# A change to a kernel

A Trainium2 kernel in Tile. Each change is traced through the code before it is run; then its result is given, and at the end why.

## The inputs

From the reference program:

~~~python
kernel_name = 'mk_adj_seq_d2_adj_512_4fa527'
~~~

The reference program's inputs, by name, type and shape:

~~~text
x: float32 [2708, 512]
adj: int32 [2708, 2708]
L0_gnn_Wq: float32 [512, 512]
L0_gnn_bq: float32 [512]
L0_gnn_Wk: float32 [512, 512]
L0_gnn_bk: float32 [512]
L0_gnn_Wv: float32 [512, 512]
L0_gnn_bv: float32 [512]
L0_gnn_Wo: float32 [512, 512]
L0_gnn_bo: float32 [512]
L0_gnn_W1: float32 [2048, 512]
L0_gnn_b1: float32 [2048]
L0_gnn_W2: float32 [512, 2048]
L0_gnn_b2: float32 [512]
L0_gnn_ln1_g: float32 [512]
L0_gnn_ln1_b: float32 [512]
L0_gnn_ln2_g: float32 [512]
L0_gnn_ln2_b: float32 [512]
L1_gnn_Wq: float32 [512, 512]
L1_gnn_bq: float32 [512]
L1_gnn_Wk: float32 [512, 512]
L1_gnn_bk: float32 [512]
L1_gnn_Wv: float32 [512, 512]
L1_gnn_bv: float32 [512]
L1_gnn_Wo: float32 [512, 512]
L1_gnn_bo: float32 [512]
L1_gnn_W1: float32 [2048, 512]
L1_gnn_b1: float32 [2048]
L1_gnn_W2: float32 [512, 2048]
L1_gnn_b2: float32 [512]
L1_gnn_ln1_g: float32 [512]
L1_gnn_ln1_b: float32 [512]
L1_gnn_ln2_g: float32 [512]
L1_gnn_ln2_b: float32 [512]
~~~

## The kernel

This version passes the check below. Parts that the changes do not touch are left out, as marked.

~~~python
from contextlib import ExitStack
import concourse.bass as bass
import concourse.tile as tile
from concourse import mybir
from concourse.masks import make_identity
from concourse._compat import with_exitstack
F32 = mybir.dt.float32
I32 = mybir.dt.int32
U16 = mybir.dt.uint16
BF16 = mybir.dt.bfloat16
AF = mybir.ActivationFunctionType
ALU = mybir.AluOpType
AX = mybir.AxisListType
PSUM = bass.MemoryType.PSUM
DRAM = bass.MemoryType.DRAM
P = 128
DM = 512
NH = 8
DK = DM // NH
FF = 2048
NC = DM // P
NP = NH // 2
NFC = FF // P
TB = 512
KB = 512
EPS = 1e-5
NEG = -1.0e9
LOWEST = -3.0e38
SAFE = 60.0
# ... lines 30 to 36 stand in the diff
KVB = 5
CXB = 3
AHEAD = 8
# ... lines 40 to 46 stand in the diff
@with_exitstack
def by_rows(ctx: ExitStack, tc: tile.TileContext, x, xT, adj, layers, out):
    nc = tc.nc
    N = x.shape[0]
    NT = (N + P - 1) // P
    NKB = (N + KB - 1) // KB
    blocks = [(b, min(TB, N - b)) for b in range(0, N, TB)]
    const = ctx.enter_context(tc.tile_pool(name="const", bufs=1))
    big = ctx.enter_context(tc.tile_pool(name="big", bufs=1))
    dram = ctx.enter_context(tc.tile_pool(name="dram", bufs=1, space=DRAM))
# ... lines 57 to 64 left out
    def chunked(ap):
        return ap.rearrange("(c p) n -> p c n", p=P)
# ... lines 67 to 70 left out
    def project(w, srcT):
        kT = big.tile([P, NP, N], F32, tag="kT", name="kT")
        v = big.tile([P, NT, DM], F32, tag="v", name="v")
        with tc.tile_pool(name="pw", bufs=1) as pw, tc.tile_pool(
            name="px", bufs=3
        ) as px, tc.tile_pool(name="pp", bufs=4, space=PSUM) as pp:
            xs = {}
            def load(i):
                b, bw = blocks[i]
                xs[i] = px.tile([P, NC, TB], F32, tag="xg", name="xg")
# ... lines 81 to 88 left out
            bq = pw.tile([P, NC], F32, name="bq")
            nc.sync.dma_start(out=bq, in_=w["bq"])
            bv = spread(pw, w["bv"], "bv")
            for i, (b, bw) in enumerate(blocks):
                if i + 1 < len(blocks):
                    load(i + 1)
                xg = xs.pop(i)
# ... lines 96 to 108 left out
                qs = px.tile([P, NC, TB], F32, tag="qs", name="qs", bufs=2)
# ... lines 110 to 136 left out
    def attend(kT, v):
        with tc.tile_pool(name="aq", bufs=2) as aq, tc.tile_pool(
            name="am", bufs=2
        ) as am, tc.tile_pool(name="asc", bufs=4) as asc, tc.tile_pool(
            name="apt", bufs=6
        ) as apt, tc.tile_pool(name="asm", bufs=4) as asm, tc.tile_pool(
            name="ps_s", bufs=2, space=PSUM
        ) as ps_s, tc.tile_pool(name="ps_t", bufs=2, space=PSUM) as ps_t, tc.tile_pool(
            name="ps_c", bufs=2, space=PSUM
        ) as ps_c:
            ready = {}
# ... lines 148 to 259 left out
            def finish(t, j, s, rb, ct):
                weigh(t, j, s, rb, ct)
                if j == NP - 1:
                    q0, r = t * P, min(P, N - t * P)
                    nc.gpsimd.dma_start(out=chunked(cT_d)[:, :, q0 : q0 + r], in_=ct[:, :, :r])
# ... lines 265 to 276 left out
    def feed_forward(w, src, dst, dstT):
        w1 = big.tile([P, NC, FF], F32, tag="kT", name="w1")
        w2 = big.tile([P, NFC, DM], F32, tag="v", name="w2")
        with tc.tile_pool(name="fw", bufs=1) as fw, tc.tile_pool(
            name="fx", bufs=2
        ) as fx, tc.tile_pool(name="fh", bufs=NFC) as fh, tc.tile_pool(
            name="fs", bufs=4
        ) as fs, tc.tile_pool(name="ps_o", bufs=2, space=PSUM) as ps_o, tc.tile_pool(
            name="ps_t", bufs=2, space=PSUM
        ) as ps_t, tc.tile_pool(name="ps_f", bufs=3, space=PSUM) as ps_f:
# ... lines 287 to 294 left out
            def load(i):
                b, bw = blocks[i]
                cg = fx.tile([P, NC, TB], F32, tag="cg", name="cg")
                nc.sync.dma_start(out=cg[:, :, :bw], in_=chunked(cT_d)[:, :, b : b + bw])
                xs = []
# ... lines 300 to 335 left out
            def after_attention(i):
                b, bw = blocks[i]
                cg, xs = inputs.pop(i)
                hs = []
# ... lines 340 to 355 left out
            def turn(i, hs):
                b, bw = blocks[i]
# ... lines 358 to 363 left out
            def hidden(i, hT):
                b, bw = blocks[i]
# ... lines 366 to 380 left out
            def finish(i, hs, fts):
                b, bw = blocks[i]
                oT = None
                if dstT is not None:
                    oT = fx.tile([P, NC, TB], F32, tag="cg", name="oT")
                for n, t0 in enumerate(range(0, bw, P)):
                    r = min(P, bw - t0)
                    ps = ps_o.tile([P, DM], F32, tag="po", name="po")
                    for f in range(NFC):
                        nc.tensor.matmul(
                            ps[:r],
                            fts[f][:, t0 : t0 + r],
                            w2[:, f, :],
                            start=(f == 0),
                            stop=(f == NFC - 1),
                        )
                    z = fs.tile([P, DM], F32, tag="z", name="z", bufs=3)
                    nc.vector.tensor_tensor(z[:r], ps[:r], hs[n][:r], ALU.add)
                    norm(z, r, g2, e2)
                    nc.gpsimd.dma_start(out=dst[b + t0 : b + t0 + r, :], in_=z[:r])
                    if oT is not None:
                        flip(z, r, oT, t0)
                if oT is not None:
                    nc.gpsimd.dma_start(out=chunked(dstT)[:, :, b : b + bw], in_=oT[:, :, :bw])
            hs = after_attention(0)
            hT = turn(0, hs)
            for i in range(len(blocks)):
                more = i + 1 < len(blocks)
# ... lines 409 to 415 left out
                if more:
                    hs = hs_next
    for n, w in enumerate(layers):
        last = n == len(layers) - 1
# ... lines 420 to 423 left out
def by_edges(ctx: ExitStack, tc: tile.TileContext, x, xT, adj, layers, out, good):
    nc = tc.nc
    N = x.shape[0]
    NT = (N + P - 1) // P
    LW = N - (NT - 1) * P
    NL = len(layers)
    assert len(CAPS) == NT and max(CAPS) < LIST
    by_hand = (
        mybir.EngineType.PE,
        mybir.EngineType.Activation,
        mybir.EngineType.SP,
    )
    ctx.enter_context(tc.manual_schedule(engines=set(by_hand)))
    const = ctx.enter_context(tc.tile_pool(name="const", bufs=1))
    dram = ctx.enter_context(tc.tile_pool(name="dram", bufs=1, space=DRAM))
    wts = ctx.enter_context(tc.tile_pool(name="wts", bufs=1))
    rows = ctx.enter_context(tc.tile_pool(name="rows", bufs=1))
    small = ctx.enter_context(tc.tile_pool(name="small", bufs=4))
    dn = ctx.enter_context(tc.tile_pool(name="dn", bufs=2))
    ps_a = ctx.enter_context(tc.tile_pool(name="ps_a", bufs=1, space=PSUM))
    ps_f = ctx.enter_context(tc.tile_pool(name="ps_f", bufs=3, space=PSUM))
    ps = ctx.enter_context(tc.tile_pool(name="ps", bufs=3, space=PSUM))
    own = {}
    all_made = []
    at = None
    ident = const.tile([P, P], F32, name="ident")
    make_identity(nc, ident)
    ones = const.tile([P, P], F32, name="ones")
    nc.gpsimd.memset(ones, 1.0)
    mhalf = const.tile([P, 1], F32, name="mhalf")
    nc.gpsimd.memset(mhalf, -0.5)
    idx = const.tile([P, NT, LIST], I32, name="idx")
    minus = const.tile([P, NT, LIST], F32, name="minus")
    ident_i = const.tile([P, NT], I32, name="ident_i")
# ... lines 458 to 460 left out
    q_d = [dram.tile([N, DM], F32, name=f"q_d{n}") for n in range(NL)]
# ... lines 462 to 464 left out
    def chunked(ap):
        return ap.rearrange("(c p) n -> p c n", p=P)
    def matrix(w, name, tag, by=None):
        src = chunked(w[name])
        t = wts.tile([P, src.shape[1], src.shape[2]], F32, tag=tag, name=tag)
        if by:
# ... lines 471 to 496 left out
    def project(xs, r, wm, name, other=False):
        o = (ps_f if other else ps).tile([P, DM], F32, tag="f" if other else "g", name=name)
        if r <= Q4:
            for c in range(NC):
                nc.tensor.matmul(
                    o[c * Q4 : c * Q4 + r], xs(c), wm[:, c, :], start=True, stop=True
                )
            return o
        for c in range(NC):
            nc.tensor.matmul(o[:r], xs(c), wm[:, c, :], start=(c == 0), stop=(c == NC - 1))
        return o
    def rest(o, r):
        return [o[q * Q4 : q * Q4 + r] for q in range(1, 4)] if r <= Q4 else []
    def plus_rest(to, o, r, scale=None):
        for part in rest(o, r):
            if scale is None:
                nc.vector.tensor_tensor(to, part, to, ALU.add)
            else:
                nc.vector.scalar_tensor_tensor(to, part, scale, to, ALU.mult, ALU.add)
    def finish(steps):
        for _ in steps:
            pass
    def column(w, name):
        t = small.tile([P, NC], F32, tag=name, name=name, bufs=1)
        nc.sync.dma_start(out=t, in_=w[name].rearrange("o (c p) -> p (o c)", p=P))
        return t
# ... lines 523 to 528 stand in the diff
        for code in codes:
            nc.gpsimd.iota(
                halves(code, U16, 0),
                [[1, N]],
                base=1,
# ... lines 534 to 547 stand in the diff
            [[P, NT], [1, 1]],
            base=0,
# ... lines 550 to 556 stand in the diff
            base=LIST,
# ... lines 558 to 564 stand in the diff
            [[1, P]],
            ALU.is_gt,
            0.0,
            base=0,
            channel_multiplier=-1,
        )
        new = dn.tile([P, NC, 2 * P], F32, tag="hT", name="new", bufs=1)
        new = new.rearrange("p c t -> p (c t)")[:, : NT * 32]
        new = new.rearrange("p (g c) -> p g c", c=32)
        nc.gpsimd.memset(new, 0.0)
        nc.gpsimd.dma_start(
            out=rec_d[: (NT - 1) * P, :].rearrange("(g p) c -> p g c", p=P),
            in_=new[:, : NT - 1, :],
        )
        nc.gpsimd.dma_start(out=rec_d[(NT - 1) * P :, :], in_=new[:LW, NT - 1, :])
        full = []
        def kept():
            t, tops = full.pop(0)
            nc.gpsimd.tensor_copy(eighth[: size(t), t, :], tops[: size(t), :, 7])
        def lists(t):
# ... lines 585 to 589 left out
            nc.gpsimd.tensor_tensor(
                aj[:r, q0 : q0 + r], aj[:r, q0 : q0 + r], diag[:r, :r], ALU.add
# ... lines 592 to 594 left out
            tops = pa.tile([P, len(parts), 8], F32, tag="tops", name="tops", bufs=3)
            for k, (m, mw) in enumerate(parts):
                nc.vector.max(out=tops[:r, k, :], in_=code[:r, m : m + mw])
            full.append((t, tops))
            left = tops.rearrange("p k e -> p (k e)")
            for k in range(0, LIST, 8):
                nc.vector.max(out=top[:r, t, k : k + 8], in_=left[:r])
                if k + 8 < LIST:
                    cb = pa.tile([P, len(parts) * 8], F32, tag="cb", name="cb")
                    nc.vector.match_replace(
                        out=cb[:r],
                        in_to_replace=top[:r, t, k : k + 8],
                        in_values=left[:r],
                        imm_value=0.0,
                    )
                    left = cb
# ... lines 611 to 630 stand in the diff
            nc.vector.memset(b2[:, :, 0, :], 0.0)
            for t in range(1, half):
# ... lines 633 to 639 stand in the diff
                b2[:, 1, :, :],
# ... lines 641 to 669 stand in the diff
                w = half * LIST
                nc.tensor.matmul(
                    pr[:, :w],
                    tri,
                    hot[:, ts, :].rearrange("p t e -> p (t e)"),
# ... lines 675 to 677 left out
                nc.tensor.matmul(
                    pr[:, :w],
                    ones,
                    before[:, ts, :].rearrange("p t e -> p (t e)"),
                    start=False,
                    stop=True,
                )
                nc.vector.tensor_tensor(
                    hot[:, ts, :].rearrange("p t e -> p (t e)"),
                    hot[:, ts, :].rearrange("p t e -> p (t e)"),
# ... lines 688 to 698 stand in the diff
                    out_offset=bass.IndirectOffsetOnAxis(ap=ranks[:r, t : t + 1], axis=0),
                    in_=rec[:r, t, :],
                    in_offset=None,
                    bounds_check=N - 1,
                    oob_is_err=False,
                )
# ... lines 705 to 710 stand in the diff
                    in_=rec_d[a * P : b * P, :].rearrange("(g p) c -> p g c", p=P),
# ... lines 712 to 719 stand in the diff
                        move.ins.name,
                        mybir.DependencyInfo(
                            mybir.DependencyClass.Sync, mybir.DependencyReason.DATA
# ... lines 723 to 756 stand in the diff
        next(halves)
        for c in range(NC):
            nc.sync.dma_start(out=wk[:, c, :], in_=chunked(w["Wk"])[:, c, :])
            if c == 0:
                cols = [given_column(w, "bk")]
        cols.append(given_column(w, "bq"))
        finish(halves)
        turning = turned_row(cols[0], "bk", 1.0)
        bk = next(turning)
# ... lines 766 to 853 stand in the diff
    def own_rows(g):
        r = size(g)
        xr = dn.tile([P, DM], F32, tag="row", name="xr", bufs=3)
        gather(xr[:r], x, ident_i[:r, g : g + 1])
        return xr
    def turned_own(g, xr):
        zT = dn.tile([P, NC, P], F32, tag="cT", name="zT", bufs=3)
        flip(xr, size(g), zT[:, :, : size(g)])
        return zT
    def own_query(g, zT, to, bq, wq):
        r = size(g)
        q = project(lambda c: zT[:, c, :r], r, wq, "q")
        nc.vector.scalar_tensor_tensor(to[:r], q[:r], DK**-0.5, bq[:r], ALU.mult, ALU.add)
        plus_rest(to[:r], q, r, DK**-0.5)
# ... lines 868 to 879 left out
    def checked():
        sc = at.tile([P, LIST, NH], F32, tag="sc", name="checks", bufs=2)
        sc = sc.rearrange("p s h -> p (s h)")
        longer, most, least = sc[:, :NT], sc[:, NT : NT + 1], sc[:, NT + 1 : NT + 3]
        nc.vector.memset(least, 0.0)
        for g in range(NT):
            nc.gpsimd.tensor_copy(longer[:, g : g + 1], minus[:, g, CAPS[g] : CAPS[g] + 1])
        nc.vector.tensor_reduce(most, longer, AX.X, ALU.max)
        nc.vector.tensor_scalar(flags[:, 1:2], most, 0.0, None, ALU.is_lt)
        nc.vector.tensor_reduce(least[:, 0:1], minus[:, : NT - 1, 0], AX.X, ALU.min)
        nc.vector.tensor_copy(least[:LW, 1:2], minus[:LW, NT - 1, 0:1])
        nc.vector.tensor_scalar(flags[:, 2:4], least, 0.0, None, ALU.is_equal)
    def fetch(n, to, table, g):
        r = size(g)
        if n == 0:
            gather(to[:r], table, ident_i[:r, g : g + 1])
        else:
            nc.sync.dma_start(out=to[:r], in_=table[g * P : g * P + r, :])
    def gather(to, table, s):
        return nc.gpsimd.indirect_dma_start(
            out=to,
            out_offset=None,
            in_=table[:, :],
            in_offset=bass.IndirectOffsetOnAxis(ap=s, axis=0),
            bounds_check=N - 1,
# ... lines 905 to 911 stand in the diff
            return None
        q = at.tile([P, DM], F32, tag="q", name="q", bufs=QB)
        fetch(n, q, q_d[n], g)
        return q
    def chunks_of(g):
        S = CAPS[g]
        k = (S + SLOTS - 1) // SLOTS
        cuts = [-(-S * i // k) for i in range(k + 1)]
        return [(g, a, b - a) for a, b in zip(cuts, cuts[1:])]
    class Tile:
        def __init__(self, g, q):
            self.g, self.r, self.q = g, size(g), q
            self.sc = at.tile([P, LIST, NH], F32, tag="sc", name="sc", bufs=2)
            self.p = at.tile([P, LIST, NH], F32, tag="p", name="p", bufs=2)
            self.acc = None
        def weights(self, kv, s0, c):
            r = self.r
            nc.vector.tensor_tensor(
                kv[:r, :c, :DM],
                kv[:r, :c, :DM],
# ... lines 932 to 940 left out
        def weigh(self, kv, s0, c):
# ... lines 942 to 949 left out
            to = self.acc[:r] if s0 == 0 else kv[:r, :, DM:]
# ... lines 951 to 990 left out
        def divided(self):
            r = self.r
            cx = at.tile([P, DM], F32, tag="cx", name="cx", bufs=CXB)
            for h in range(NH):
                hd = slice(h * DK, (h + 1) * DK)
# ... lines 996 to 999 left out
    places = []
    written = [[] for _ in range(NL)]
    def rows_of_keys(n):
        if n == NL - 1 and not places:
            places.extend([None] * KVB + ["wk", "wv"])
        elif n < NL - 1 and all_made and not places:
            places.extend([None] * KVB + ["wq"])
        tag = places[0] if places else None
        if places:
            places.append(places.pop(0))
        if tag is None:
            return at.tile([P, SLOTS, 2 * DM], F32, tag="kv", name="kv", bufs=KVB)
        kv = wts.tile([P, NC, DM], F32, tag=tag, name="kv")
# ... lines 1013 to 1020 stand in the diff
                for move in written[n]:
                    tc.add_manual_dep(
                        load.ins,
                        move.ins.name,
                        mybir.DependencyInfo(
# ... lines 1026 to 1029 left out
                written[n].clear()
            ready.append(kv)
            if len(ready) > EARLY:
                yield ready.pop(0)
        yield from ready
# ... lines 1035 to 1047 left out
    def flip(z, r, to, shift=None):
# ... lines 1049 to 1058 left out
    class Layer:
# ... lines 1060 to 1072 left out
        def load_w1(self, j, by=nc.sync):
# ... lines 1074 to 1078 left out
        def load_w2(self, j, by=nc.sync):
            t = wts.tile([P, 2, DM], F32, tag=f"w2_{j}", name="w2")
            by.dma_start(out=t, in_=chunked(self.w["W2"])[:, 2 * j : 2 * j + 2, :])
            self.w2.append(t)
        def load_second(self, part, temp, later=None):
# ... lines 1084 to 1100 left out
        def load_next(self):
            nxt = layers[self.n + 1]
# ... lines 1103 to 1105 left out
        def preloaded(self, tiles, temp):
            places = []
            for _ in range(2):
                both = at.tile([P, SLOTS, DM], F32, tag="acc", name="zTs", bufs=2)
                places += [both[:, i] for i in range(SLOTS)]
            places += [at.tile([P, DM], F32, tag="cx", name="zTs", bufs=CXB) for _ in range(CXB)]
            places.append(temp())
            places = [place.rearrange("p (c t) -> p c t", c=NC) for place in places]
            for g, place in zip(tiles, places):
                nc.sync.dma_start(out=place, in_=zT_d[self.n][g])
            return list(zip(tiles, places))
        def queries(self, tiles):
            zTs = []
            for i in range(len(tiles) + 1):
                while len(zTs) < min(i + 3, len(tiles)):
                    zT = dn.tile([P, NC, P], F32, tag="cT", name="zT", bufs=3)
# ... lines 1122 to 1128 left out
        def query(self, g, zT):
            r = size(g)
            q = project(lambda c: zT[:, c, :r], r, self.wq, "q")
            qs = dn.tile([P, DM], F32, tag="row", name="qs", bufs=3)
# ... lines 1133 to 1138 left out
        def kept(self):
            if self.due:
                g, qs = self.due
# ... lines 1142 to 1144 left out
        def attended(self, block, got):
            cTs, hs = [], []
            for g in block:
                r = size(g)
                cx = got.pop(g)
                cT = dn.tile([P, NC, P], F32, tag="cT", name="cT", bufs=3)
                flip(cx, r, cT[:, :, :r], self.bv)
                xb = dn.tile([P, DM], F32, tag="row", name="xb", bufs=3)
                fetch(self.n, xb, x if self.n == 0 else xb_d[self.n], g)
                cTs.append((g, r, cT, xb))
            yield
            for g, r, cT, xb in cTs:
                o = project(lambda c: cT[:, c, :r], r, self.wo, "o")
                h = dn.tile([P, DM], F32, tag="h", name="h", bufs=4)
                nc.vector.tensor_tensor(h[:r], o[:r], xb[:r], ALU.add)
                plus_rest(h[:r], o, r)
                if self.n == 0:
                    nc.vector.tensor_tensor(h[:r], h[:r], self.bo[:r], ALU.add)
                norm(h, r, self.g1, self.e1b2)
                hs.append(h)
                yield
            yield hs
        def turned(self, block, hs):
            hT = dn.tile([P, NC, 2 * P], F32, tag="hT", name="hT", bufs=1)
            c0 = 0
# ... lines 1170 to 1174 left out
        def feed_forward(self, block, hs, hT):
# ... lines 1176 to 1179 left out
            if apart:
                wide = [
                    at.tile([P, SLOTS, 2 * DM], F32, tag="kv", name="fts", bufs=KVB)
# ... lines 1183 to 1185 left out
            def second(f, only=None):
                c0 = 0
# ... lines 1188 to 1200 left out
            def quarters(f):
                c0 = 0
# ... lines 1203 to 1256 left out
        def keys_values(self, block, zs):
            n = self.n + 1
            kvs = at.tile([P, SLOTS, 2 * DM], F32, tag="kv", name="kvs", bufs=KVB)
            zTs = []
            for g, z in zip(block, zs):
                r = size(g)
                zT = dn.tile([P, NC, P], F32, tag="cT", name="zT", bufs=3)
                if r < P:
                    nc.gpsimd.memset(zT, 0.0)
                flip(z, r, zT[:, :, :r], self.nbo)
                zTs.append(zT)
            yield
            for i, (g, z, zT) in enumerate(zip(block, zs, zTs)):
                r = size(g)
                kv = kvs[:, i, :]
                k = project(lambda c: zT[:, c, :r], r, self.kv[0], "k")
                nc.vector.tensor_tensor(kv[:r, :DM], k[:r], self.bk[:r], ALU.add)
                plus_rest(kv[:r, :DM], k, r)
                v = project(lambda c: zT[:, c, :r], r, self.kv[1], "v")
                nc.scalar.copy(kv[:r, DM:], v[:r])
                plus_rest(kv[:r, DM:], v, r)
                nc.sync.dma_start(out=zT_d[n][g], in_=zT)
                nc.sync.dma_start(out=xb_d[n][g * P : g * P + r, :], in_=z[:r])
                yield
            for i, g in enumerate(block):
                r = size(g)
                written[n].append(
                    put(kv_d[n], ident_i[:r, g : g + 1], kvs[:r, i, :], f"kv{n}")
# ... lines 1285 to 1310 stand in the diff
                    while q is None:
                        q = asked(n, g)
# ... lines 1313 to 1320 stand in the diff
                done.append((t, kv, s0, c, last))
            else:
                done.append(None)
            t3, t2, t1 = done[-4:-1]
            if t1:
# ... lines 1326 to 1328 left out
            if t3 and t3[-1]:
                got[t3[0].g] = t3[0].divided()
            yield c / SLOTS if step else 0.2
        nc.vector.tensor_reduce(flags[:, 4 + n : 5 + n], peak, AX.X, ALU.max)
# ... lines 1333 to 1336 left out
    def advance(more):
        nonlocal credit
        credit = min(credit + more, 1.5)
        while credit > 0 and len(got) < CXB - 1:
            cost = next(ahead, None)
            if cost is None:
                break
            credit -= cost
    def through(k):
        while blocks[k][-1] not in got:
            next(ahead)
    got = {}
    ahead = attend(0, got)
    early, sums = {}, []
    def beside_keys(t):
        if t == NT - 5:
            now.load_first()
        if t > NT - 3:
# ... lines 1355 to 1384 stand in the diff
            streamed = now.queries(order[8 : 2 * AHEAD])
            got = {}
            ahead = attend(n, got)
            with tc.manual_schedule(engines={mybir.EngineType.DVE}):
                for _ in range(2):
                    now.query(*pool.pop(0))
                next(ahead)
                next(streamed)
                while pool:
                    advance(0.4)
                    now.query(*pool.pop(0))
                for i in range(2 * AHEAD - 10):
                    advance(0.4)
                    next(streamed)
                through(0)
                early[n] = now.attended(blocks[0], got)
                next(early[n])
                for _ in blocks[0]:
                    next(early[n])
                finish(streamed)
# ... lines 1405 to 1411 left out
        for k, block in enumerate(blocks):
            more = k + 1 < NB
# ... lines 1414 to 1416 left out
            for f, zs in enumerate(now.feed_forward(block, hs, hT)):
# ... lines 1418 to 1439 left out
                if not last:
# ... lines 1441 to 1443 left out
                    if (k, f) == (0, 13):
                        now.kv.append(matrix(nxt.w, "Wv", "wv", nc.scalar))
                    if (k, f) == (NB - 1, 0):
                        finish(ahead)
                        places.clear()
                        now.wq = matrix(nxt.w, "Wq", "wq")
                    if f == 1 and k in (1, 3):
                        i, name, scale = (1, "bk", 1.0) if k == 1 else (0, "bq", DK**-0.5)
                        turning = turned_row(now.cols[i], name, scale)
                        rows_of = now if k == 1 else nxt
                        setattr(rows_of, name, next(turning))
                    if f == 3 and k in (1, 3):
                        finish(turning)
                if not last and not more:
                    if f % 2:
                        nxt.load_w1(f // 2)
                        if f > 2:
                            nxt.load_w2(f // 2 - 1)
                    if f == 6:
                        nxt.load_first()
# ... lines 1464 to 1470 stand in the diff
            if more:
                hs = hs_next
        finish(ahead)
        if last:
            checked()
        else:
            nxt.wq = now.wq
# ... lines 1478 to 1484 stand in the diff
            now = nxt
    held = small.tile([P, 1], F32, tag="held", name="held", bufs=1)
    nc.vector.tensor_reduce(held, flags, AX.X, ALU.min)
    pr = ps.tile([P, DM], F32, tag="g", name="pr")
    nc.tensor.matmul(pr[:1, :1], ones[:, :1], held, start=True, stop=True)
    nc.vector.tensor_copy(good, pr[:1, :1])
def gnn_transformer(tc: tile.TileContext, x, xT, adj, layers, out):
    nc = tc.nc
    with tc.tile_pool(name="result", bufs=1) as result:
        good = result.tile([1, 1], F32, name="good")
        by_edges(tc, x, xT, adj, layers, out, good)
        redo = result.tile([1, 1], I32, name="redo")
        nc.vector.tensor_scalar(redo, good, P - 0.5, None, ALU.is_lt)
        again = nc.values_load(redo[0:1, 0:1], min_val=0, max_val=1)
        with tc.If(again > 0):
            by_rows(tc, x, xT, adj, layers, out)
_MATRICES = ("Wq", "Wk", "Wv", "Wo", "W1", "W2")
_COLUMNS = ("bq", "bk", "b1")
# ... lines 1503 to 1514 left out
        return nc.dram_tensor(name, a.shape, _mybir.dt.from_np(a.dtype), kind="ExternalInput").ap()
# ... lines 1516 to 1533 left out
~~~

## The check

Each version is built for the chip and then run in the instruction-level simulator with its race detector on. The run must end, and the outputs must be finite and agree with the reference within bounds. A version can fail by a data race, a semaphore race, a deadlock, NaN or inf, wrong values, a read of memory that it has not written, or a refusal by the build. The simulator fills memory that was never written with NaN and refuses most reads of bytes that still belong to an earlier tile. Tile gives a tile its slot at its first write; tiles of one tag take their slots in the order in which the code first writes them, while other ready work may be reordered; a deadlock over slots is found when the kernel is built.

## Change 1, to the kernel above

~~~diff
--- before.py
+++ after.py
@@ -30,7 +30,8 @@
 LIST = 24
 SEG = 247
 Q4 = 32
-CAPS = (22, 14, 13, 12, 12, 11, 11, 10, 10, 9, 9, 9, 9, 8, 8, 8, 7, 7, 7, 6, 5, 3)
+CAPS = (22, 14, 13, 12, 12, 11, 11, 10, 10, 9, 9, 9, 9, 8, 8, 8, 7, 7, 6, 5, 18, 3)
+FRESH, STAR = 20, 18
 SLOTS = 2
 QB = 3
 LAG = 3
@@ -40,7 +41,6 @@
 XB, XBS = 256, 11
 LEAD = 1.3
 QT = 6
-OWN = 13
 EARLY = 3
 FIRST = 5
 PACE = (0.62, 0.72)
@@ -523,6 +523,16 @@
     def size(g):
         return min(P, N - g * P)
     def lists_of(pa):
+        room = {}
+        def carve(where, words, *shape):
+            if where not in room:
+                t = wts.tile([P, NC, XB], F32, tag=where, name="lists")
+                room[where] = [t.rearrange("p c n -> p (c n)"), 0]
+            t, a = room[where]
+            room[where][1] = a + words
+            assert a + words <= NC * XB
+            t = t[:, a : a + words]
+            return t.rearrange("p (a b) -> p a b", b=shape[0]) if shape else t
         codes = [pa.tile([P, N], F32, tag=f"code{i}", name="code", bufs=1) for i in range(2)]
         def halves(code, kind, i):
             return code.bitcast(kind).rearrange("p (n two) -> p n two", two=2)[:, :, i]
@@ -534,14 +544,14 @@
                 channel_multiplier=0,
                 allow_small_or_imprecise_dtypes=True,
             )
-        diag = pa.tile([P, P], I32, tag="diag", name="diag", bufs=1)
+        diag = carve("w2_3", P).bitcast(I32)
         nc.gpsimd.tensor_copy(diag, ident)
         parts = [(m, min(SEG, N - m)) for m in range(0, N, SEG)]
-        eighth = pa.tile([P, NT, len(parts)], F32, tag="eighth", name="eighth", bufs=1)
+        eighth = carve("w2_3", NT * len(parts), len(parts))
         nc.gpsimd.memset(eighth[:, NT - 1, :], 0.0)
-        top = pa.tile([P, NT, LIST], F32, tag="top", name="top", bufs=1)
+        top = carve("w2_3", NT * LIST, LIST)
         nc.gpsimd.memset(top[:, NT - 1, :], 0.0)
-        rec = pa.tile([P, NT, 32], F32, tag="rec", name="rec", bufs=1)
+        rec = carve("w1_3", NT * 32, 32)
         nc.gpsimd.memset(rec, 0.0)
         nc.gpsimd.iota(
             rec[:, :, LIST : LIST + 1],
@@ -550,7 +560,7 @@
             channel_multiplier=1,
             allow_small_or_imprecise_dtypes=True,
         )
-        by = pa.tile([P, LIST], F32, tag="by", name="by", bufs=1)
+        by = carve("w1_3", LIST)
         nc.gpsimd.iota(
             by,
             [[-1, LIST]],
@@ -558,7 +568,7 @@
             channel_multiplier=0,
             allow_small_or_imprecise_dtypes=True,
         )
-        tri = pa.tile([P, P], F32, tag="tri", name="tri", bufs=1)
+        tri = carve("w1_4", P)
         nc.gpsimd.affine_select(
             tri,
             ones,
@@ -611,20 +621,25 @@
         def counted():
             while full:
                 kept()
-            big = lambda name: pa.tile([P, NT, LIST], F32, tag=name, name=name, bufs=1)
-            has = big("has")
+            has = carve("w1_4", NT * LIST, LIST)
             nc.vector.tensor_scalar(has, top, 0.5, None, ALU.is_gt)
             low = top.bitcast(U16).rearrange("p t (e two) -> p t e two", two=2)[:, :, :, 0]
-            count = pa.tile([P, NT], F32, tag="count", name="count", bufs=1)
+            count = carve("w1_3", NT)
             nc.vector.tensor_reduce(count, has, AX.X, ALU.add)
-            hot = big("hot")
+            nc.vector.tensor_tensor(rec[:, :, :LIST], has, low, ALU.mult)
+            hot = carve("w2_4", NT * LIST, LIST)
             nc.vector.tensor_tensor(
                 hot,
                 count.unsqueeze(2).to_broadcast([P, NT, LIST]),
                 by.unsqueeze(1).to_broadcast([P, NT, LIST]),
                 ALU.is_equal,
             )
-            before = big("before")
+            nc.vector.memset(hot[:, STAR, :], 0.0)
+            yield
+            nc.gpsimd.tensor_copy(ident_i[:, FRESH : FRESH + 1], rec[:, STAR, LIST : LIST + 1])
+            listed_as(slice(FRESH, FRESH + 1), rec[:, STAR : STAR + 1, :LIST])
+            most = carve("w1_3", 1)
+            before = has
             half = NT // 2
             halved = lambda big: big.rearrange("p (h t) e -> p h t e", h=2)
             b2, h2 = halved(before), halved(hot)
@@ -633,7 +648,7 @@
                 nc.vector.tensor_tensor(
                     b2[:, :, t, :], b2[:, :, t - 1, :], h2[:, :, t - 1, :], ALU.add
                 )
-            a2 = pa.tile([P, 2, LIST], F32, tag="sum0", name="sum0", bufs=1)
+            a2 = carve("w1_3", 2 * LIST, LIST)
             nc.vector.tensor_tensor(a2, b2[:, :, half - 1, :], h2[:, :, half - 1, :], ALU.add)
             nc.vector.tensor_tensor(
                 b2[:, 1, :, :],
@@ -641,29 +656,27 @@
                 a2[:, 0, :].unsqueeze(1).to_broadcast([P, half, LIST]),
                 ALU.add,
             )
-            a = pa.tile([P, LIST], F32, tag="sum1", name="sum1", bufs=1)
+            a = carve("w1_3", LIST)
             nc.vector.tensor_tensor(a, a2[:, 0, :], a2[:, 1, :], ALU.add)
-            run = pa.tile([P, LIST], F32, tag="run0", name="run0", bufs=1)
+            run = carve("w1_4", LIST)
             nc.vector.memset(run[:, 0:1], 0.0)
             nc.vector.tensor_copy(run[:, 1:], a[:, : LIST - 1])
-            step, k = 1, 1
+            step = 1
             while step < LIST:
-                nxt = pa.tile([P, LIST], F32, tag=f"run{k}", name=f"run{k}", bufs=1)
+                nxt = carve("w1_4", LIST)
                 nc.vector.tensor_copy(nxt[:, :step], run[:, :step])
                 nc.vector.tensor_tensor(
                     nxt[:, step:], run[:, step:], run[:, : LIST - step], ALU.add
                 )
-                run, step, k = nxt, 2 * step, k + 1
+                run, step = nxt, 2 * step
             nc.vector.tensor_tensor(
                 before, before, run.unsqueeze(1).to_broadcast([P, NT, LIST]), ALU.add
             )
-            most = pa.tile([P, 1], F32, tag="most", name="most", bufs=1)
             nc.vector.tensor_reduce(most, eighth, AX.XY, ALU.max)
             nc.vector.tensor_scalar(flags[:, 0:1], most, 0.5, None, ALU.is_le)
-            nc.vector.tensor_tensor(rec[:, :, :LIST], has, low, ALU.mult)
-            return hot, before, half
+            yield hot, before, half
         def ranked(hot, before, half):
-            at = pa.tile([P, NT], F32, tag="at", name="at", bufs=1)
+            places = carve("w1_3", NT)
             for h in range(2):
                 ts = slice(h * half, (h + 1) * half)
                 pr = ps_a.tile([P, DM], F32, tag=f"a{h}", name="pr")
@@ -688,11 +701,17 @@
                     pr[:, :w],
                     ALU.mult,
                 )
-                nc.vector.tensor_reduce(at[:, ts], hot[:, ts, :], AX.X, ALU.add)
-            ranks = pa.tile([P, NT], I32, tag="ranks", name="ranks", bufs=1)
-            nc.vector.tensor_copy(ranks, at)
+                nc.vector.tensor_reduce(places[:, ts], hot[:, ts, :], AX.X, ALU.add)
+            over = carve("w1_3", NT)
+            nc.vector.tensor_scalar(
+                over, places, FRESH * P - 0.5, float(P), ALU.is_gt, ALU.mult
+            )
+            ranks = carve("w1_3", NT).bitcast(I32)
+            nc.vector.tensor_tensor(ranks, places, over, ALU.add)
             moved = []
             for t in range(NT):
+                if t == STAR:
+                    continue
                 r = size(t)
                 move = nc.gpsimd.indirect_dma_start(
                     out=rec_d[:, :],
@@ -705,6 +724,7 @@
                 tc.declare_no_dep(move.ins, group="moved", reason="no two tokens have one rank")
                 tc.add_to_no_dep_group("moved", move.ins)
                 moved.append(move)
+                yield
             def back(a, b):
                 load = nc.gpsimd.dma_start(
                     out=new[:, a:b, :],
@@ -712,8 +732,9 @@
                 )
                 return load
             first, last = NT - FIRST, NT - 1
+            some = back(first, FRESH)
             rest = nc.gpsimd.dma_start(out=new[:LW, last, :], in_=rec_d[last * P :, :])
-            for load in (rest, back(first, last), back(0, first)):
+            for load in (some, rest, back(0, first)):
                 for move in moved:
                     tc.add_manual_dep(
                         load.ins,
@@ -723,34 +744,40 @@
                         ),
                         reason="every list is in its place",
                     )
-            nc.gpsimd.tensor_copy(ident_i[:, first:], new[:, first:, LIST])
-        def listed(start):
-            ts = slice(NT - FIRST, NT) if start else slice(0, NT - FIRST)
-            if not start:
-                nc.gpsimd.tensor_copy(ident_i[:, ts], new[:, ts, LIST])
-            some = new[:, ts, :LIST]
+            nc.gpsimd.tensor_copy(ident_i[:, first:FRESH], new[:, first:FRESH, LIST])
+        def listed_as(ts, some):
             nc.vector.tensor_scalar(idx[:, ts, :], some, 1.0, 1.0, ALU.max, ALU.subtract)
             nc.vector.tensor_scalar(minus[:, ts, :], some, 0.0, NEG, ALU.is_equal, ALU.mult)
+        def listed(start):
+            parts = [(NT - FIRST, FRESH)] if start else [(0, NT - FIRST), (FRESH + 1, NT)]
+            for a, b in parts:
+                ts = slice(a, b)
+                if not start:
+                    nc.gpsimd.tensor_copy(ident_i[:, ts], new[:, ts, LIST])
+                listed_as(ts, new[:, ts, :LIST])
         return lists, counted, ranked, listed
     def first(w, meanwhile):
+        nonlocal at
         xg = []
+        stream = [XBS - 1] + list(range(XBS - 1))
+        stream += stream[:-1]
         def load():
             i = len(xg)
-            b = i % XBS * XB
+            b = stream[i] * XB
             bw = min(XB, N - b)
             t = wts.tile([P, NC, XB], F32, tag=f"w1_{5 + i % 3}", name="xg")
             xg.append(t)
             step = bw if i else P
             for a in range(0, bw, step):
-                nc.sync.dma_start(
-                    out=t[:, :, a : a + step], in_=chunked(xT)[:, :, b + a : b + a + step]
-                )
+                e = min(a + step, bw)
+                nc.sync.dma_start(out=t[:, :, a:e], in_=chunked(xT)[:, :, b + a : b + e])
                 yield
         def tokens(t, again):
-            i, c0 = t * P // XB, t * P % XB
-            if c0 == 0 and len(xg) < 2 * XBS:
+            b, c0 = t * P // XB, t * P % XB
+            i = stream.index(b) + (XBS if again and b != stream[XBS - 1] else 0)
+            if c0 == 0 and i != XBS - 1 + again * XBS and len(xg) < len(stream):
                 finish(load())
-            xs = xg[i + again * XBS]
+            xs = xg[i]
             return lambda c: xs[:, c, c0 : c0 + size(t)]
         wk = wts.tile([P, NC, DM], F32, tag="wk", name="wk")
         halves = load()
@@ -766,88 +793,102 @@
         wv = matrix(w, "Wv", "wv")
         pa = tc.tile_pool(name="pa", bufs=2)
         lists, counted, ranked, listed = lists_of(pa.__enter__())
+        counts = counted()
         done, before = 0, None
-        for t in range(NT):
+        by_turns = ExitStack()
+        for i, t in enumerate([NT - 2, NT - 1] + list(range(NT - 2))):
             r = size(t)
+            if i == NT - 2:
+                by_turns.enter_context(tc.manual_schedule(engines={mybir.EngineType.DVE}))
+                next(counts)
             xs = tokens(t, 0)
-            kv = wts.tile([P, 2 * DM], F32, tag=f"w2_{5 + t % 3}", name="kvs")
+            kv = wts.tile([P, 2 * DM], F32, tag=f"w2_{5 + i % 3}", name="kvs")
             k = project(xs, r, wk, "k")
-            if t == 0:
+            if i == 0:
                 finish(turning)
             nc.vector.tensor_tensor(kv[:r, :DM], k[:r], bk[:r], ALU.add)
+            plus_rest(kv[:r, :DM], k, r)
             v = project(xs, r, wv, "v", other=True)
             nc.scalar.copy(kv[:r, DM:], v[:r])
+            plus_rest(kv[:r, DM:], v, r)
             if before:
                 nc.scalar.dma_start(**before)
-            if t == NT - 1:
-                counts = counted()
-            plus_rest(kv[:r, :DM], k, r)
-            plus_rest(kv[:r, DM:], v, r)
             before = dict(out=kv_d[0][t * P : t * P + r, :], in_=kv[:r])
-            if t == 0:
+            if i == 0:
                 finish(load())
-            while done < min(NT, 1 + LEAD * t):
+            while done < min(NT, 1 + LEAD * i):
                 lists(done)
                 done += 1
-            meanwhile(t)
-            if t == QT:
+            meanwhile(i)
+            if i == QT:
                 wq = matrix(w, "Wq", "wq")
                 turning = turned_row(cols[1], "bq", DK**-0.5)
                 bq = next(turning)
                 finish(turning)
         nc.scalar.dma_start(**before)
-        return bq, wq, counts, ranked, listed, pa, tokens
-    def first_queries(bq, wq, counts, ranked, listed, pa, tokens, meanwhile):
-        nonlocal at
+        counts = next(counts)
+        by_turns.close()
+        pa.__exit__(None, None, None)
+        at = ctx.enter_context(tc.tile_pool(name="at", bufs=2))
+        return bq, wq, counts, ranked, listed, tokens
+    def first_queries(bq, wq, counts, ranked, listed, tokens, meanwhile):
         made = []
         def written():
-            t, qs = made.pop(0)
-            if t + 2 < NT:
-                out = q_d[0][t * P : (t + 2) * P, :].rearrange("(two p) c -> p two c", p=P)
-                nc.sync.dma_start(out=out, in_=qs)
+            ts, qs = made.pop(0)
+            if len(ts) == 2 and ts[1] == ts[0] + 1 and ts[1] < NT - 1:
+                out = q_d[0][ts[0] * P : (ts[0] + 2) * P, :]
+                nc.sync.dma_start(out=out.rearrange("(two p) c -> p two c", p=P), in_=qs)
                 return
-            for i in range(2):
-                r = size(t + i)
-                nc.sync.dma_start(out=q_d[0][(t + i) * P : (t + i) * P + r, :], in_=qs[:r, i])
-        for t in range(NT):
+            for i, t in enumerate(ts):
+                nc.sync.dma_start(out=q_d[0][t * P : t * P + size(t), :], in_=qs[: size(t), i])
+        def new_q(g):
+            own[g] = at.tile([P, DM], F32, tag="q", name="q", bufs=QB)
+            return own[g]
+        moving = None
+        tiles = [STAR] + [t for b in range(STAR // 2, NT // 2) for t in (2 * b, 2 * b + 1)]
+        tiles = [t for i, t in enumerate(tiles) if i == 0 or t != STAR]
+        tiles += range(STAR // 2 * 2)
+        for j, t in enumerate(tiles):
             r = size(t)
-            if t % 2 == 0 and made:
-                written()
-            q = project(tokens(t, 1), r, wq, "q", other=t % 2 > 0)
-            if t == 1:
-                ranked(*counts)
-                xrs = [own_rows(g) for g in order[:3]]
-            if t % 2 == 0:
-                qs = wts.tile([P, 2, DM], F32, tag=f"w2_{5 + t // 2 % 3}", name="qs")
-                made.append((t, qs))
-            nc.vector.scalar_tensor_tensor(
-                qs[:r, t % 2], q[:r], DK**-0.5, bq[:r], ALU.mult, ALU.add
-            )
-            plus_rest(qs[:r, t % 2], q, r, DK**-0.5)
-            if t == OWN - 1:
+            q = project(tokens(t, 1), r, wq, "q", other=j % 2 > 0)
+            if j == 0:
+                to = new_q(FRESH)
+                nc.vector.scalar_tensor_tensor(to, q, DK**-0.5, bq, ALU.mult, ALU.add)
+                next(ahead)
+            else:
+                if not made or len(made[-1][0]) == 2:
+                    if len(made) > 1:
+                        written()
+                    qs = wts.tile([P, 2, DM], F32, tag=f"w2_{5 + j // 2 % 3}", name="qs")
+                    made.append(([], qs))
+                i = len(made[-1][0])
+                made[-1][0].append(t)
+                nc.vector.scalar_tensor_tensor(
+                    qs[:r, i], q[:r], DK**-0.5, bq[:r], ALU.mult, ALU.add
+                )
+                plus_rest(qs[:r, i], q, r, DK**-0.5)
+            if j == 2:
+                moving = ranked(*counts)
+                for _ in range(8):
+                    next(moving, None)
+            if j > 2:
+                advance(0.75)
+                if j < 10:
+                    next(moving, None)
+                    next(moving, None)
+                else:
+                    finish(moving)
+            if j == 11:
+                xr = own_rows(order[1])
+            if j == 18:
                 listed(True)
-                pa.__exit__(None, None, None)
-                at = ctx.enter_context(tc.tile_pool(name="at", bufs=2))
-                for g in order[:3]:
-                    own[g] = at.tile([P, DM], F32, tag="q", name="q", bufs=QB)
-                to = dict(own)
-                next(ahead)
-            if t == OWN:
-                zTs = [turned_own(g, xr) for g, xr in zip(order, xrs)]
-                for g, zT in zip(blocks[0], zTs):
-                    own_query(g, zT, to[g], bq, wq)
-                    advance(0.5)
-            if t == OWN + 1:
+                advance(1.5)
+            if j == 19:
                 listed(False)
-                xr = own_rows(order[3])
-            if t == OWN + 4:
-                own_query(order[2], zTs[2], to[order[2]], bq, wq)
-                zT = turned_own(order[3], xr)
-            meanwhile(t)
-            if t == NT - 1:
-                g = order[3]
-                own[g] = at.tile([P, DM], F32, tag="q", name="q", bufs=QB)
-                own_query(g, zT, own[g], bq, wq)
+            if j == 20:
+                zT = turned_own(order[1], xr)
+                own_query(order[1], zT, new_q(order[1]), bq, wq)
+            meanwhile(j)
         while made:
             written()
         all_made.append(True)
@@ -905,7 +946,6 @@
             oob_is_err=False,
         )
     def asked(n, g):
-        r = size(g)
         if g in own:
             return own.pop(g)
         if n == 0 and not all_made:
@@ -1013,8 +1053,12 @@
         return kv.rearrange("p c n -> p (c n)").rearrange("p (s n) -> p s n", s=SLOTS)
     def loads(n):
         ready = []
+        order = orders[n]
         for g, s0, c in (chunk for g in order for chunk in chunks_of(g)):
             r = size(g)
+            if n == 0 and g == order[1] and s0 == 0:
+                yield from ready
+                ready = []
             kv = rows_of_keys(n)
             for s in range(s0, s0 + c):
                 load = gather(kv[:r, s - s0, :], kv_d[n], idx[:r, g, s : s + 1])
@@ -1285,26 +1329,39 @@
                 )
             yield
     now = Layer(0, layers[0])
-    blocks = [(20, 19), (18, 17), (7, 9), (6, 10), (5, 11), (0, 16)]
+    blocks = [(FRESH, 19), (18, 17), (7, 9), (6, 10), (5, 11), (0, 16)]
     blocks += [(1, 15), (2, 14), (3, 13), (4, 12), (NT - 1, 8)]
+    plans = [blocks]
+    blocks = [(19, 18), (17, 16), (7, 9), (6, 10), (5, 11), (0, 15)]
+    blocks += [(FRESH, 14), (1, 13), (2, 12), (3, 4), (NT - 1, 8)]
+    plans.append(blocks)
     NB = len(blocks)
-    order = [g for block in blocks for g in block]
+    orders = [[g for block in blocks for g in block] for blocks in plans]
+    blocks, order = plans[0], orders[0]
     def attend(n, got):
         peak = small.tile([P, NT], F32, tag="peak", name="peak", bufs=1)
         nc.vector.memset(peak, 0.0)
         loaded = loads(n)
+        order = orders[n]
         steps = []
         for g in order:
             cuts = chunks_of(g)
             steps += [(g, s0, c, i, i + 1 == len(cuts)) for i, (_, s0, c) in enumerate(cuts)]
-            if g == order[1]:
+            if g == order[1] or (n == 0 and g == order[0]):
                 steps += [None] * 3
+            if n == 0 and g == order[0]:
+                steps.append("more")
         steps += [None] * 3
         kv = next(loaded)
+        begun = True
         yield 0.0
         q = asked(n, order[0])
         done = [None] * 3
-        for k, step in enumerate(steps):
+        for step in steps:
+            if step == "more":
+                kv, begun = next(loaded), True
+                yield 1.0
+                continue
             if step:
                 g, s0, c, i, last = step
                 if i == 0:
@@ -1313,8 +1370,9 @@
                         if q is None:
                             yield None
                     t, q = Tile(g, q), None
-                if k > 0:
+                if not begun:
                     kv = next(loaded)
+                begun = False
                 t.weights(kv, s0, c)
                 if i > 0 and q is None and g != order[-1]:
                     q = asked(n, order[order.index(g) + 1])
@@ -1355,30 +1413,34 @@
             now.load_second(t + 2 - NT, temp, sums)
             now.load_w1(t + 2 - NT)
             now.load_w2(t + 2 - NT)
-    def beside_queries(t):
-        if t == 3:
+    def beside_queries(j):
+        if j == 3:
             for total, other in sums:
                 nc.vector.tensor_tensor(total, total, other, ALU.add)
-        if len(now.w2) < 5:
+        if len(now.w2) < 3 or (j > 18 and len(now.w2) < 5):
             now.load_w1(len(now.w1), nc.scalar)
             now.load_w2(len(now.w2), nc.scalar)
-        if t > OWN:
-            advance(1.0 if t < NT - 3 else 0.6)
-        if t == NT - 3:
+        if j == NT - 2:
+            advance(1.0)
+        if j == NT - 1:
             through(0)
-            early[0] = now.attended(blocks[0], got)
-            next(early[0])
-        if t == NT - 2:
-            for _ in blocks[0]:
-                next(early[0])
+            early[0] = both(*(now.attended((g,), got) for g in blocks[0]))
+    def both(a, b):
+        hs = []
+        for part in (a, b):
+            *_, h = part
+            hs += h
+        yield hs
     def temp():
         return dn.tile([P, DM], F32, tag="h", name="temp", bufs=4)
     with tc.manual_schedule(engines={mybir.EngineType.Pool}):
         made = first(layers[0], beside_keys)
         with tc.manual_schedule(engines={mybir.EngineType.DVE}):
             first_queries(*made, beside_queries)
+            early[0] = list(early[0])
     behind, pool = None, []
     for n in range(NL):
+        blocks, order = plans[n], orders[n]
         last = n == NL - 1
         nxt = None if last else Layer(n + 1, layers[n + 1])
         if n > 0:
@@ -1464,7 +1526,7 @@
                         nxt.load_second(0, temp)
                     if f == 7:
                         finish(ahead)
-                        pool += nxt.preloaded(order[:8], temp)
+                        pool += nxt.preloaded(orders[n + 1][:8], temp)
             in_order.close()
             if not last:
                 behind = now.keys_values(block, zs)
@@ -1478,7 +1540,7 @@
             for _ in range(2):
                 nxt.query(*pool.pop(0))
             nxt.kept()
-            for g in order[:2]:
+            for g in orders[n + 1][:2]:
                 own[g] = asked(n + 1, g)
             finish(behind)
             behind = None
~~~

### Trace

1. Hunks in order.
- `CAPS` is reordered (slot 20 cap 18, slot 19 cap 5). `FRESH, STAR = 20, 18` appears and `OWN` goes.
- `carve` places the list work in `wts` tags `w2_3`, `w1_3`, `w1_4`, `w2_4`.
- `counted` becomes a generator. It zeroes `hot[:, STAR, :]` and fills slot 20 of `idx`, `minus` and `ident_i` straight from `rec`.
- `ranked` becomes a generator, skips tile 18, and shifts ranks past 2560 by 128. `listed` is split around slot 20.
- `stream` and `tokens` change the order of `xT` blocks. The key loop starts with tiles 20 and 21.
- `first_queries` gets a new tile order, `moving`, `advance(0.75)`, and `listed(True)` at j = 18.
- `loads` drains before `order[1]`. `attend` gains the `"more"` step and `begun`. `plans`/`orders` give each layer its own order, and `beside_queries` is retimed.

2. Sizes. `SEG` 247, `Q4` 32, 22 caps and XBS·XB = 2816 fit N = 2708, so NT = 22, LW = 20 and `parts` has 11 entries. Carved words, limit 4·256 = 1024:
- w2_3: 128 + 242 + 528 = 898.
- w1_3: 704 + 24 + 22 + 1 + 48 + 24 + 22 + 22 + 22 = 889.
- w1_4: 128 + 528 + 24 + 5·24 = 800.
- w2_4: 528.

The assert holds for each.

3. Is `before = has` destructive? `count` and `rec[:, :, :LIST]` read `has` ahead of `nc.vector.memset(b2[:, :, 0, :], 0.0)`, and nothing reads `has` as a mask later. Harmless.

4. Ranks. Leaving tile 18 out gives 2580 ranks, 0..2579. The test `FRESH * P - 0.5` catches 2560..2579, and +128 gives 2688..2707, the 20 rows of tile 21. Rows 2560..2687 of `rec_d` stay zero and are not loaded: `back(17, 20)`, `rest`, `back(0, 17)`. Slot 20 comes from `rec[:, STAR, ...]` with matching shapes [P,1] and [P,1,24]. Consistent.

5. Block stream: [10, 0..9, 10, 0..8], length 21. First load: bw = 148, step 128, pieces 0:128 and 128:148.
- First pass: t = 20 reads xg[0] and loads xg[1], then `finish(load())` loads xg[2]. t = 0 reads xg[1] and loads xg[3] on `w1_5`, which held xg[0], already used by 20 and 21. t = 16 reads xg[9] and loads xg[11]. t = 18 reads xg[10] without a load.
- Second pass: tiles 18, 19, 20, 21, 0..17. t = 18 keeps xg[10] and loads xg[12] over xg[9]. t = 20 reads xg[11] and loads xg[13] over xg[10]. t = 0 reads xg[12]. t = 16 reads xg[20], block 8.

Every index is in place before its read.

6. Are all lists ready at `next(counts)` (i = 20)? At i = 17, 1 + 1.3·17 = 23.1, so `done` reaches 22 there. `kept()` then empties `full`. Ready.

7. The `ranked` generator: 21 moves give 21 yields. j = 2 takes 8, j = 3..9 takes 14, so the 22nd call at j = 9 issues the loads back and the copy into `ident_i[:, 17:20]`. `finish(moving)` from j = 10 finds an ended generator. `own_rows(19)` at j = 11 comes after that copy. Fine.

8. The first loads: at j = 0 `next(ahead)` runs `loads(0)` on slot 20, whose nine chunks have c = 2. Four are gathered before the first yield. `idx[:, 20, :]` was written by `listed_as` in the second half of `counted`. Chunks 0..5 come from the running yield and 6..8 from `yield from ready`. That is nine loads for nine steps, so slot 19 is not touched until `"more"` calls `next(loaded)`.

9. When does `"more"` run? Slot 19 needs `idx[:, 19, :]`, written only in `listed(True)`, part (17, 20), at j = 18. `advance(0.75)` runs from j = 3, and `beside_queries` adds none before j = 20. Each chunk costs 1.0 and each None step 0.2. With credit starting from 0 (its initial line is left out), the total at j is 0.75·(j − 2), and a step is taken while the sum spent is below it.
- j = 3: chunk 0, credit −0.25. j = 4: chunk 1, −0.5. j = 5: chunk 2, −0.75. j = 6: credit 0, none.
- j = 7, 8, 9: chunks 3, 4, 5. j = 10: none. j = 11, 12, 13: chunks 6, 7, 8, leaving −0.75. j = 14: 0, none.
- j = 15: 0.75. Three Nones leave 0.15, still above 0, so the next step is `"more"`.

10. Does another test stop it at j = 15? `len(got) < CXB - 1` is 1 < 2, since only slot 20 is in `got`. The `q is None` wait stands only in the following step, for g = 19 and i = 0, after the gathers. No guard tests that the lists are present. The new condition in `loads`, `g == order[1] and s0 == 0`, drains `ready` and goes straight on. A positive initial credit could bring `"more"` earlier.

11. Effect at j = 15. `order[1]` is 19, cap 5, chunks of 1, 2, 2. Those and the first of slot 18 (the fourth `ready` entry) issue gathers with `idx[:r, g, s : s + 1]`. Their writer, `nc.vector.tensor_scalar(idx[:, ts, :], some, ...)`, is emitted three turns later. Pool and DVE are both in manual order here, and a read that precedes its write in the program gets no dependency on it; the later write waits for the gather instead. The old code called `listed(True)` just before `next(ahead)`, an order now gone for slots 17..19. The gather therefore takes offsets from bytes of `idx` nobody has written. Even if out-of-range offsets were skipped (`bounds_check=N - 1`), the `kv` rows would stay unfilled in a reused slot and `t.weights` would read them.

12. Could it lock up instead? The four new `kv` tiles need slots of chunks up to 7, all consumed in earlier DVE instructions. `listed(True)` waits only for those gathers. No cycle shows.

13. Rest. `w1_3`/`w2_3` are refilled from j = 19, after the last read of `rec` at j = 9. `new_q(19)` is the second of QB = 3. In `plans[1]` all 22 slots appear once: 19, 18, 17, 16, 7, 9, 6, 10, 5, 11, 0, 15, 20, 14, 1, 13, 2, 12, 3, 4, 21, 8. Nothing further.

14. Weighing. The rank shift, block stream and carving hold together. The early `"more"` at j = 15 is fixed by program order, not by timing, so it would be met on every schedule. What could change it is a left-out initial credit well below zero, or a left-out fill of `idx`, which would turn the fault into wrong values. The expected first failure is a read of `idx` for slot 19 (and 18) before it has been written.

Verdict before the run: it reads memory that it has not written, or goes out of bounds (chance of passing: 17 in 100).

### Result

The version read memory that it had not written, or went out of bounds.

~~~text
RuntimeError: Attempt to read data for sbuf tensor idx_96 (id: 10) accessed memory that's uninitialized
~~~

## Trying a fix

Steps 9 to 11 hold: the tensor `idx_96` is `idx`, gathered for slots 19 and 18 by `"more"` before `listed(True)`. The writer must precede that turn. Filling the lists at j = 11, after `moving` has ended, keeps the pacing and both lists.

~~~diff
--- before.py
+++ after.py
@@ -881,6 +881,6 @@
             if j == 11:
                 xr = own_rows(order[1])
+                listed(True)
             if j == 18:
-                listed(True)
                 advance(1.5)
             if j == 19:
~~~

The loads back are issued at j = 9, so `listed(True)` at j = 11 has its source and precedes `"more"` at j = 15. Slot 19 waits for its query at j = 20, so the lists filled at j = 19 precede further gathers. DVE now waits earlier for the moves, but those need only earlier DVE work, so no cycle appears. Left-out lines or a second fault hidden by this one remain the risk. Chance of passing: 82 in 100.

The patched version passed the check.

The pass confirms that `idx` was read before its writer; the patched version was not run on a chip. It cures that fault: `listed(True)` now stands before the turn of `"more"`, and DVE meets its wait for the load back at j = 11. Even an initial credit of 1.5 keeps `"more"` after j = 11; j = 15 assumes zero. "those need only earlier DVE work" is false: the moves also need PE's `pr` and Pool's fills. A guard at `if step == "more":` that yields None until `listed(True)` has been traced would give the same order.

## Why change 1 failed

The rule comes from Tile's dependency tracking: a read traced before its write gets no wait on it, and the later write waits for the read. The old kernel was protected because `listed(True)` stood ahead of `next(ahead)` in the same turn.

A chip would be harmed too: the gathers would use leftover offsets, fetching wrong key rows or, out of range, leaving rows of `kv` unfilled, and `t.weights` consumes them.

The trace in hindsight. Steps 9 to 11 decided it, and the run bears them out.

Step 6 is false in "`done` reaches 22 there" for i = 17: at i = 16, 1 + 1.3·16 = 21.8 already lets `done` go from 21 to 22. Step 11 is false in "chunks of 1, 2, 2": the cuts for cap 5 are 0, 2, 4, 5, so 2, 2, 1. Step 12 is false in "`listed(True)` waits only for those gathers": it also reads `new`, so it waits for the load `some`, and through it for the moves. Step 1 is loose in "`CAPS` is reordered": its values change too, as one 7 goes and an 18 comes in. None of these moves the finding.

Step 9 rested on the left-out initial credit; the result fits zero but does not print it. Steps 2, 4 and 5 took N = 2708 from the printed shape of `x` and the line `N = x.shape[0]`. Step 13 did not examine that `q_d[0]` gets no rows for tile 18; slot 20 takes its query from `own` instead, and the patched version passed with those rows unwritten.

To carry over. When a generator paced by credit is started before its inputs exist, count its turns to the first step that traces a read of them, and look for a guard there that tests for the write rather than for progress.
